# A change to a kernel

A Trainium2 kernel in raw Bass. Each change is traced through the code before it is run; then its result is given, and at the end why.

## The inputs

From the reference program:

~~~python
kernel_name = 'mk_gps_d1_gnn_r8_c06a70'
~~~

The reference program's inputs, by name, type and shape:

~~~text
x: float32 [6250, 512]
src: int32 [100000]
dst: int32 [100000]
L0_gnn_W_src: float32 [512, 512]
L0_gnn_b_src: float32 [512]
L0_gnn_W_dst: float32 [512, 512]
L0_gnn_b_dst: float32 [512]
L0_gnn_W_val: float32 [512, 512]
L0_gnn_b_val: float32 [512]
L0_gnn_attn_l: float32 [8, 64]
L0_gnn_attn_r: float32 [8, 64]
L0_mix_W_qkv: float32 [512, 1536]
L0_mix_random_matrix: float32 [64, 32]
L0_mix_W_out: float32 [512, 512]
L0_mix_b_out: float32 [512]
L0_ffn_Wr: float32 [512, 8]
L0_ffn_W1: float32 [8, 512, 256]
L0_ffn_W2: float32 [8, 256, 512]
~~~

## The kernel

This version passes the check below. Parts that the changes do not touch are left out, as marked.

~~~python
from contextlib import ExitStack
import numpy as np
import concourse.bass as bass
from concourse import mybir
F32 = mybir.dt.float32
I32 = mybir.dt.int32
U16 = mybir.dt.uint16
U32 = mybir.dt.uint32
BF16 = mybir.dt.bfloat16
ALU = mybir.AluOpType
ACT = mybir.ActivationFunctionType
AX = mybir.AxisListType
P = 128
N, D, E = 6250, 512, 100000
H, HF = 8, 64
HD = 32
X, XF = 8, 256
KC = D // P
NT = -(-N // P)
NP = NT * P
CH = 16
CJ = -(-E // (P * CH))
ET = CH * CJ
EP = ET * P
CL = CJ * P
ST = ET + NT - 1
BIG = 1.0e30
ROUND = 1.5 * 2.0 ** 23
NEG_SLOPE = 0.2
LN_EPS = 1e-5
U = 16
SETUP_DMAS, WEIGHT_DMAS, EXPERT_DMAS = 9, 8, 6
assert ST % U == 0 and NT % 2 == 1
SEMAPHORES = (
    "dst_scan_in", "dst_stepped", "el_idx", "el_in0", "el_in1", "el_kept", "el_stored", "ends_tp",
    "er_add", "er_hot", "er_hot_t", "er_mm", "er_split", "er_tp", "ex_exp", "ex_g", "ex_gelu",
    "ex_hmm", "ex_hs", "ex_ht", "ex_htp", "ex_lg", "ex_nmax", "ex_out", "ex_st0", "ex_st1", "ex_tp",
    "ex_x0", "ex_x1", "ex_xn", "ex_xt", "ex_ymm", "experts_in", "fin_st0", "fin_st1", "fold_mm",
    "fold_out", "fold_v", "g_in", "g_mm", "g_out", "ident_ready", "jn_1", "jn_2", "jn_3", "jn_a0",
# ... lines 40 to 42 left out
    "pj_kmin", "pj_kv", "pj_kva", "pj_mv", "pj_mvs", "pj_q", "pj_qexp", "pj_qf", "pj_qmin",
    "pj_st0", "pj_st1", "pj_tp", "pj_v", "pj_vout", "pj_x0", "pj_x1", "pj_xn", "pj_xt", "r_zeroed",
    "row_back", "row_in", "row_v", "sc_mm", "sc_out", "sc_tp", "sc_x0", "sc_x1", "sc_xn", "sc_xt",
    "scan_done", "scan_ends", "scan_v", "setup_in", "sm", "sm_diff", "src_stepped", "st_agg",
    "st_kept", "st_rstd", "st_seen", "st_sqrt", "st_var", "st_x0", "st_x1", "step_idx", "step_mm",
    "step_pv", "tab_begun", "tab_d", "tab_k", "tab_mm", "tab_ready", "tile_out", "tile_sum",
    "tp_el", "tp_el_out", "tp_m", "tp_m_out", "v_set", "weights_in")
def turns(eng, body, n=NT, u=2):
    for j in range(u):
        body(j, j, 0)
    with eng.Fori(1, n // u) as i:
        for j in range(u):
            body(i * u + j, j, i)
    for t in range(n // u * u, n):
        body(t, t % u, t // u)
def wait_past(eng, sem, t, lag):
    if not isinstance(t, int) or t >= lag:
        eng.wait_ge(sem, t + (1 - lag))
def later(t, lag):
    return not isinstance(t, int) or t >= lag
def gps_layer(nc, x, src_cols, dst_cols, dst_rows, w_src, b_src, w_dst, b_dst, w_val, b_val, attn_l,
              attn_r, w_qk_t, w_v, r_mat, w_out, b_out, w_r, w_1, w_2, out):
    el_table = nc.dram_tensor("el_table", (NP, H), F32, kind="Internal").ap()
    v_table = nc.dram_tensor("v_table", (NP, D), F32, kind="Internal").ap()
    x_mix = nc.dram_tensor("x_mix", (NP, D), F32, kind="Internal").ap()
    agg = nc.dram_tensor("agg", (NP, D + H), F32, kind="Internal").ap()
    x_mid = nc.dram_tensor("x_mid", (NP, D), F32, kind="Internal").ap()
    def rows(dram, t):
        return dram[bass.ds(t * P, P), :]
    with ExitStack() as ctx:
        def sb(name, shape, dt=F32):
            return ctx.enter_context(nc.sbuf_tensor(name, shape, dt))
        def sem(name):
            return ctx.enter_context(nc.semaphore(name))
        ident = sb("ident", [P, P])
        ident_b = sb("ident_b", [P, P], BF16)
        col_no = sb("col_no", [P, P])
        ones = sb("ones", [P, P])
        zeros = sb("zeros", [1, D])
        src_of = sb("src_of", [P, ET], I32)
        dst_of = sb("dst_of", [P, ET], I32)
        dst_f = sb("dst_f", [P, ET])
        dst_local = sb("dst_local", [P, ST])
        src_step = sb("src_step", [P, ST], I32)
        el_er = sb("el_er", [P, NT, 2 * H])
        er_parts = sb("er_parts", [P, NT, 3, H], BF16)
        er_rest = sb("er_rest", [P, NT, H])
        k_tab = sb("k_tab", [1, ST], U16)
        d_tab = sb("d_tab", [1, ST], U16)
# ... lines 92 to 95 left out
        small = sb("small", [P, 64])
        ARENA = 41400
        arena = sb("arena", [P, ARENA])
        def at(off, *shape, dt=None):
            n = int(np.prod(shape))
            assert off + n <= ARENA, (off, shape)
            v = arena[:, off:off + n]
            if dt is not None:
                v = v.bitcast(dt)
            if len(shape) == 2:
                v = v.rearrange("p (a b) -> p a b", a=shape[0])
            elif len(shape) == 3:
                v = v.rearrange("p (a b c) -> p a b c", a=shape[0], b=shape[1])
            return v
# ... lines 110 to 140 left out
        s_w = at(0, KC, D)
# ... lines 142 to 149 left out
        s_d = at(13200, ST)
        s_io = at(14200, ST)
        s_last = at(15200, ET)
        d128 = sb("d128", [P, ST])
        qn = [kf.rearrange("p (c t) -> p c t", c=2), ex[:, 1, :].rearrange("p (c t) -> p c t", c=2)]
        o = 0
        vg = at(o, U, D); o += U * D
        pv = at(o, 2, D + H); o += 2 * (D + H)
        hot = at(o, 2, P); o += 2 * P
        fin = at(o, 2, D + H); o += 2 * (D + H)
        assert o <= 2 * CL
        o = 0
# ... lines 162 to 170 left out
        ht = at(o, 2, D); o += 2 * D
        dy = at(o, 2, D); o += 2 * D
        assert o <= ARENA
        hot_b = sb("hot_b", [P, 2, P], BF16)
        hot_t = sb("hot_t", [P, 2, P], BF16)
        idx = sb("idx", [P, U], I32)
        idx_el = sb("idx_el", [P, 2, CH], I32)
        got_el = sb("got_el", [P, 2, CH, H])
        thr = sb("thr", [P, 1])
# ... lines 180 to 200 left out
        er_flat = er_parts[:].rearrange("p t i h -> p (t i h)")
        e_er_flat = e_er.rearrange("p k h -> p (k h)")
        e_el_flat = e_el.rearrange("p k h -> p (k h)")
        bank = [ctx.enter_context(nc.psum_tensor(f"bank{i}", [P, D], F32)) for i in range(7)]
        bank_b = ctx.enter_context(nc.psum_tensor("bank_b", [P, 2 * D], BF16))
        sems = {}
        def s(name):
            if name not in sems:
                sems[name] = sem(name)
            return sems[name]
# ... lines 211 to 214 left out
        def apart(eng, sem_, value):
            if not isinstance(value, int):
                value = eng.to_reg(value)
                eng.wait_ge(s("p_set"), 1)
            eng.wait_ge(sem_, value)
        def by_chunk(w):
            return w.rearrange("(c p) n -> p c n", p=P)
        def bcast(row_ap):
            return row_ap.broadcast_to([P, row_ap.shape[-1]])
        @block.sync
        def _(sp):
            for dst, src in ((src_of[:], src_cols), (dst_of[:], dst_cols), (s_w, by_chunk(w_src)),
                             (s_w2, by_chunk(w_dst)), (s_al, bcast(attn_l)), (s_ar, bcast(attn_r)),
                             (s_bs, bcast(b_src)), (s_bd, bcast(b_dst)),
                             (s_last[0:NT - 1, :].bitcast(I32), dst_cols[P - 1:P, :].broadcast_to([NT - 1, ET]))):
                sp.dma_start(dst, src).then_inc(s("setup_in"), 16)
            def stats(t, slot, r):
                wait_past(sp, s("st_seen"), t, 2)
                sp.dma_start(xs[:, slot, :], rows(x, t)).then_inc(s(f"st_x{slot}"), 16)
            turns(sp, stats)
            sp.wait_ge(s("r_zeroed"), 1)
            for dst, src in ((r_diag[0:HF, 0:HD], r_mat), (r_diag[HF:P, HD:2 * HD], r_mat),
                             (s_wqt, by_chunk(w_qk_t)), (wv, by_chunk(w_val)), (wmv, by_chunk(w_v)),
                             (wo, by_chunk(w_out)), (bv_all, bcast(b_val)), (bo_all, bcast(b_out))):
                sp.dma_start(dst, src).then_inc(s("weights_in"), 16)
            sp.wait_ge(s("st_seen"), NT)
            def scores(t, slot, r):
                wait_past(sp, s("sc_xn"), t, 2)
                sp.dma_start(xs[:, slot, :], rows(x, t)).then_inc(s(f"sc_x{slot}"), 16)
# ... lines 244 to 246 left out
            def proj(t, slot, r):
                wait_past(sp, s("pj_xn"), t, 2)
                sp.dma_start(xs[:, slot, :], rows(x, t)).then_inc(s(f"pj_x{slot}"), 16)
                if later(t, 1):
                    sp.wait_ge(s("pj_vout"), t)
                    sp.dma_start(rows(v_table, t - 1), vs[:, 1 - slot, :]).then_inc(s(f"pj_st{1 - slot}"), 16)
# ... lines 253 to 256 left out
            def mix(t, slot, r):
                wait_past(sp, s("mx_xb"), t, 2)
                sp.dma_start(xs[:, slot, :], rows(x, t)).then_inc(s(f"mx_x{slot}"), 16)
                if later(t, 1):
                    sp.wait_ge(s("mx_out"), t)
                    sp.dma_start(rows(x_mix, t - 1), vs[:, 1 - slot, :]).then_inc(s(f"mx_st{1 - slot}"), 16)
# ... lines 263 to 279 left out
            def join(t, slot, r):
                wait_past(sp, s("jn_x"), t, 2)
                sp.dma_start(da[:, slot, :], rows(agg, t)).then_inc(s(f"jn_a{slot}"), 16)
                sp.dma_start(db[:, slot, :], rows(x_mix, t)).then_inc(s(f"jn_b{slot}"), 16)
                if later(t, 1):
                    sp.wait_ge(s("jn_x"), t)
                    sp.dma_start(rows(x_mid, t - 1), dx[:, 1 - slot, :]).then_inc(s(f"jn_st{1 - slot}"), 16)
# ... lines 287 to 292 left out
            def moe(t, slot, r):
                wait_past(sp, s("ex_out"), t, 2)
                sp.dma_start(dx[:, slot, :], rows(x_mid, t)).then_inc(s(f"ex_x{slot}"), 16)
                if later(t, 1):
                    sp.wait_ge(s("ex_out"), t)
                    sp.dma_start(rows(out, t - 1), dy[:, 1 - slot, :]).then_inc(s(f"ex_st{1 - slot}"), 16)
# ... lines 299 to 304 left out
        def _(pool):
            kw = dict(allow_small_or_imprecise_dtypes=True)
            pool.memset(ident[:], 0.0).then_inc(s("p_set"), 1)
            pool.memset(ones[:], 1.0).then_inc(s("p_set"), 1)
            pool.memset(zeros[:], 0.0).then_inc(s("p_set"), 1)
            pool.wait_ge(s("p_set"), 1)
            pool.affine_select(out=ident[:], in_=ident[:], compare_op=ALU.not_equal, fill=1.0, base=0,
                               pattern=[[-1, P]], channel_multiplier=1).then_inc(s("p_set"), 1)
            pool.iota(col_no[:], [[1, P]], base=0, channel_multiplier=0, **kw).then_inc(s("p_set"), 1)
            pool.iota(thr[:], [[0, 1]], base=P, channel_multiplier=P, **kw).then_inc(s("p_set"), 1)
            pool.iota(s_io, [[1, ST]], base=0, channel_multiplier=0, **kw).then_inc(s("p_set"), 1)
            pool.iota(real_row[:], [[P, NT]], base=0, channel_multiplier=1, **kw).then_inc(s("p_row"), 1)
            pool.wait_ge(s("p_row"), 1)
            pool.tensor_scalar(real_row[:], real_row[:], float(N), None, ALU.is_lt).then_inc(s("p_set"), 1)
            pool.memset(r_diag, 0.0).then_inc(s("r_zeroed"), 1)
            pool.memset(kvt_diag, 0.0).then_inc(s("p_set"), 1)
            pool.memset(ks_diag, 0.0).then_inc(s("p_set"), 1)
            pool.memset(at_acc, 0.0).then_inc(s("p_set"), 1)
            pool.wait_ge(s("setup_in"), SETUP_DMAS * 16)
            pool.wait_ge(s("el_stored"), 16)
            def keep(t, slot, r):
                pool.wait_ge(s(f"el_in{slot}"), (r + 1) * (16 * CH))
                pool.tensor_copy(e_el_flat[:, bass.ds(t * P, P)], got_el[:, slot].rearrange("p c h -> p (c h)"))\
                    .then_inc(s("el_kept"), 1)
            def gather(t, slot, r):
                wait_past(pool, s("el_kept"), t, 2)
                pool.tensor_copy(idx_el[:, slot, :], src_of[:, bass.ds(t * CH, CH)])\
                    .then_inc(s("el_idx"), 1)
                apart(pool, s("el_idx"), t + 1)
                for c in range(CH):
                    pool.indirect_dma_start(got_el[:, slot, c, :], None, el_table,
                                            bass.IndirectOffsetOnAxis(ap=idx_el[:, slot, c:c + 1], axis=0))\
                        .then_inc(s(f"el_in{slot}"), 16)
                if later(t, 1):
                    keep(t - 1, 1 - slot, (r - 1 if slot == 0 else r))
            turns(pool, gather, CJ)
            keep(CJ - 1, (CJ - 1) % 2, (CJ - 1) // 2)
            for name, n in (("pj_st0", NT // 2 + 1), ("pj_st1", NT // 2), ("mx_st0", NT // 2 + 1), ("mx_st1", NT // 2)):
                pool.wait_ge(s(name), 16 * n)
            pool.wait_ge(s("src_stepped"), ST)
            pool.wait_ge(s("p_ready"), 1)
            def values(t, j, r):
                if j % 8 == 0:
                    wait_past(pool, s("step_pv"), t, 9)
                    pool.tensor_copy(idx[:, j:j + 8], src_step[:, bass.ds(t, 8)]).then_inc(s("step_idx"), 1)
                    apart(pool, s("step_idx"), r * (U // 8) + (j // 8 + 1))
                if later(t, U):
                    apart(pool, s("step_pv"), t + (1 - U))
                pool.indirect_dma_start(vg[:, j, :], None, v_table,
                                        bass.IndirectOffsetOnAxis(ap=idx[:, j:j + 1], axis=0))\
                    .then_inc(gathered[j], 16)
            turns(pool, values, ST, U)
        @block.scalar
        def _(act):
            act.wait_ge(s("fold_mm"), KC)
            for c in range(KC):
                act.activation(wqk[:, c, :], bank[c][:], ACT.Copy).then_inc(s("fold_out"), 1)
            act.wait_ge(s("st_var"), 1)
            act.activation(rstd[:], rstd[:], ACT.Sqrt).then_inc(s("st_sqrt"), 1)
            def scores(t, slot, r):
                act.wait_ge(s("sc_tp"), t + 1)
                wait_past(act, s("sc_mm"), t, 2)
                act.activation(xt[:, slot, :], bank[slot][:], ACT.Copy).then_inc(s("sc_xt"), 1)
            turns(act, scores)
            act.wait_ge(s("sc_mm"), NT)
            def proj(t, slot, r):
                act.wait_ge(s("pj_tp"), t + 1)
                wait_past(act, s("pj_q"), t, 2)
                act.activation(xt[:, slot, :], bank[slot][:], ACT.Copy).then_inc(s("pj_xt"), 1)
                act.wait_ge(s("pj_mv"), t + 1)
                act.activation(mv, bank[3][:], ACT.Copy).then_inc(s("pj_mvs"), 1)
                act.wait_ge(s("pj_kmin"), t + 1)
                act.activation(ex[:, 0, :], ex[:, 0, :], ACT.Exp).then_inc(s("pj_kexp"), 1)
                act.wait_ge(s("pj_qmin"), t + 1)
                act.activation(ex[:, 1, :], ex[:, 1, :], ACT.Exp).then_inc(s("pj_qexp"), 1)
            turns(act, proj)
            act.wait_ge(s("g_mm"), 1)
            for c in range(2):
                act.activation(g_mat[:, c, :], bank[c][:], ACT.Copy).then_inc(s("g_out"), 1)
            def expand(t, slot, r):
                k = act.value_load(k_tab[0:1, bass.ds(t, 1)], min_val=0, max_val=ET - 1)
                act.activation(src_step[:, bass.ds(t, 1)], src_of[:, bass.ds(k, 1)], ACT.Copy).then_inc(s("src_stepped"), 1)
                act.wait_ge(s("er_tp"), t + 1)
                wait_past(act, s("er_mm"), t, 2)
                act.activation(hot_t[:, slot, :], bank_b[:, slot * D:slot * D + P], ACT.Copy).then_inc(s("er_hot_t"), 1)
            turns(act, expand, ST)
            for g in range(-(-CJ // 4)):
                n = min(4, CJ - 4 * g)
                act.wait_ge(s("tp_el"), g + 1)
                act.activation(t_el[:, g * D:g * D + n * P], bank[g % 4][:, 0:n * P], ACT.Copy).then_inc(s("tp_el_out"), 1)
            m_flat = e_m.rearrange("p k h -> p (k h)")
            for g in range(-(-CJ // 4)):
                n = min(4, CJ - 4 * g)
                act.wait_ge(s("tp_m"), g + 1)
                act.activation(m_flat[:, 4 * g * P:(4 * g + n) * P], bank[g % 4][:, 0:n * P], ACT.Copy).then_inc(s("tp_m_out"), 1)
            act.wait_ge(s("sm_diff"), 1)
            act.activation(e_el, e_el, ACT.Exp).then_inc(s("p_ready"), 1)
            def finish(t, slot, r):
                act.wait_ge(s("tile_sum"), t + 1)
                if later(t, 2):
                    act.wait_ge(s(f"fin_st{slot}"), r * 16)
                act.activation(fin[:, slot, 0:D], bank[0][:], ACT.Copy)
                act.activation(fin[:, slot, D:D + H], bank[1][:, 0:H], ACT.Copy).then_inc(s("tile_out"), 1)
                act.wait_ge(s("tile_out"), t + 1)
                act.dma_start(rows(agg, t), fin[:, slot, :]).then_inc(s(f"fin_st{slot}"), 16)
# ... lines 410 to 412 left out
            def moe(t, slot, r):
                act.wait_ge(s("ex_tp"), t + 1)
                if later(t, 2):
                    act.wait_ge(s("ex_hmm"), 4 * t - 4)
                act.activation(dt_[:, slot, :], bank[slot][:], ACT.Copy).then_inc(s("ex_xt"), 1)
                act.wait_ge(s("ex_nmax"), t + 1)
                act.activation(pr[:], lg[:], ACT.Exp, bias=nmax[:], accum_out=psum_[:]).then_inc(s("ex_exp"), 1)
                for q in range(4):
                    act.wait_ge(s("ex_hmm"), 4 * t + (q + 1))
                    if q >= 2 or later(t, 1):
                        act.wait_ge(s("ex_htp"), 4 * t + (q - 1))
                    act.activation(hs[:, q % 2, :], bank[2 + q % 2][:], ACT.Gelu).then_inc(s("ex_gelu"), 1)
            turns(act, moe)
        @block.vector
        def _(dve):
            dve.wait_ge(s("p_set"), 11)
            dve.tensor_copy(ident_b[:], ident[:]).then_inc(s("ident_ready"), 1)
            dve.memset(mean_var[:], 0.0).then_inc(s("v_set"), 1)
            dve.wait_ge(s("setup_in"), SETUP_DMAS * 16)
            dve.tensor_copy(dst_f[:], dst_of[:]).then_inc(s("v_set"), 1)
            R_ = NT - 1
            dve.tensor_copy(s_last[0:R_, :], s_last[0:R_, :].bitcast(I32)).then_inc(s("v_set"), 1)
            dve.wait_ge(s("v_set"), 3)
            dve.tensor_scalar(s_d[0:R_, 0:ET], s_last[0:R_, :], thr[0:R_, :], None, ALU.is_lt).then_inc(s("v_set"), 1)
            dve.wait_ge(s("v_set"), 4)
            dve.tensor_reduce(small[0:R_, 0:1], s_d[0:R_, 0:ET], AX.X, ALU.add).then_inc(s("v_set"), 1)
            dve.wait_ge(s("v_set"), 5)
            dve.scalar_tensor_tensor(small[0:R_, 1:2], thr[0:R_, :], 1.0 / P, small[0:R_, 0:1], ALU.mult, ALU.add)\
                .then_inc(s("v_set"), 1)
            dve.wait_ge(s("v_set"), 6)
            dve.tensor_scalar(s_cnt[0:R_, :], s_io[0:R_, :], small[0:R_, 1:2], None, ALU.is_ge).then_inc(s("tab_begun"), 1)
            n = 0
            for w, a, b, lo in ((s_w, s_al, s_bs, 0), (s_w2, s_ar, s_bd, H)):
# ... lines 446 to 483 left out
            def stats(t, slot, r):
                dve.wait_ge(s(f"st_x{slot}"), (r + 1) * 16)
                wait_past(dve, s("st_agg"), t, 1)
                dve.bn_stats(bn[:], xs[:, slot, :]).then_inc(s("st_seen"), 1)
                wait_past(dve, s("st_kept"), t, 1)
                apart(dve, s("st_seen"), t + 1)
                dve.bn_aggr(ag[:], bn[:]).then_inc(s("st_agg"), 1)
                dve.wait_ge(s("st_agg"), t + 1)
                dve.tensor_copy(mv_flat[:, bass.ds(t * 2, 2)], ag[:]).then_inc(s("st_kept"), 1)
# ... lines 493 to 498 left out
            def normed(out_, in_, t):
                return dve.tensor_scalar(out_, in_, mv_flat[:, bass.ds(t * 2, 1)], rstd[:, bass.ds(t, 1)],
                                         ALU.subtract, ALU.mult)
            def score_out(t, slot):
                dve.wait_ge(s("sc_mm"), t + 1)
                dve.tensor_tensor(el_er_flat[:, bass.ds(t * 2 * H, 2 * H)], bank[2 + slot][:, 0:2 * H], blr, ALU.add).then_inc(s("sc_out"), 1)
            def scores(t, slot, r):
                dve.wait_ge(s(f"sc_x{slot}"), (r + 1) * 16)
                wait_past(dve, s("sc_tp"), t, 1)
                normed(xn, xs[:, slot, :], t).then_inc(s("sc_xn"), 1)
                if later(t, 1):
                    score_out(t - 1, 1 - slot)
# ... lines 511 to 515 left out
                dve.tensor_copy(er_parts[:, :, i, :], rest).then_inc(s("er_split"), 1)
                dve.wait_ge(s("er_split"), 2 * i + 1)
                if i < 2:
                    dve.tensor_tensor(er_rest[:], rest, er_parts[:, :, i, :], ALU.subtract).then_inc(s("er_split"), 1)
                    dve.wait_ge(s("er_split"), 2 * i + 2)
            dve.wait_ge(s("weights_in"), WEIGHT_DMAS * 16)
            def kv_add(t):
                dve.wait_ge(s("pj_kv"), t + 1)
                wait_past(dve, s("pj_kva"), t, 1)
                dve.tensor_tensor(at_acc, at_acc, bank[6][:, 0:KC * HF + 2], ALU.add).then_inc(s("pj_kva"), 1)
# ... lines 526 to 567 left out
            def mix(t, slot, r):
# ... lines 569 to 575 left out
                dve.wait_ge(s("mx_norm"), t + 1)
                dve.tensor_scalar(ex[:, 0, :], bank[slot][:, 0:2 * P], 1e-6, None, ALU.add).then_inc(s("mx_n1"), 1)
                dve.wait_ge(s("mx_n1"), t + 1)
                dve.reciprocal(ex[:, 0, :], ex[:, 0, :]).then_inc(s("mx_n2"), 1)
# ... lines 580 to 585 left out
                dve.tensor_tensor(vs[:, slot, :], vs[:, slot, :], bank[2 + slot][:], ALU.add).then_inc(s("mx_out"), 1)
            turns(dve, mix)
            dve.memset(e_er, 0.0).then_inc(s("er_add"), 1)
            def er_add(t, slot):
                k = dve.value_load(k_tab[0:1, bass.ds(t, 1)], min_val=0, max_val=ET - 1)
                dve.wait_ge(s("er_mm"), t + 1)
                dve.wait_ge(s("er_add"), t + 1)
                dve.tensor_tensor(e_er_flat[:, bass.ds(k * H, H)], e_er_flat[:, bass.ds(k * H, H)], bank[slot][:, 0:H],
                                  ALU.add).then_inc(s("er_add"), 1)
            def expand(t, slot, r):
                k = dve.value_load(k_tab[0:1, bass.ds(t, 1)], min_val=0, max_val=ET - 1)
                dve.tensor_tensor(dst_local[:, bass.ds(t, 1)], dst_f[:, bass.ds(k, 1)], d128[:, bass.ds(t, 1)],
                                  ALU.subtract).then_inc(s("dst_stepped"), 1)
                dve.wait_ge(s("dst_stepped"), t + 1)
                wait_past(dve, s("er_tp"), t, 2)
                dve.tensor_scalar(hot_b[:, slot, :], col_no[:], dst_local[:, bass.ds(t, 1)], None, ALU.is_equal)\
                    .then_inc(s("er_hot"), 1)
                if later(t, 1):
                    er_add(t - 1, 1 - slot)
            turns(dve, expand, ST)
            er_add(ST - 1, (ST - 1) % 2)
            dve.wait_ge(s("dst_scan_in"), 16 * CH)
            dve.tensor_tensor(t_pen[:, 1:CL], dst_scan[:, 1:CL], dst_scan[:, 0:CL - 1], ALU.not_equal).then_inc(s("scan_v"), 1)
            dve.tensor_copy(edge_first[:, 0:1], dst_scan[:, 0:1])
            dve.tensor_copy(edge_first[:, 1:2], dst_scan[:, CL - 1:CL])
            dve.memset(t_pen[:, 0:1], 0.0)
            dve.memset(t_pen[:, CL:CL + 1], 0.0).then_inc(s("scan_v"), 1)
            dve.wait_ge(s("scan_v"), 2)
            dve.tensor_scalar(t_pen[:, 1:CL], t_pen[:, 1:CL], -BIG, None, ALU.mult).then_inc(s("scan_v"), 1)
            dve.wait_ge(s("scan_v"), 3)
            dve.wait_ge(s("tp_el_out"), -(-CJ // 4))
            dve.tensor_tensor_scan(t_run, t_pen[:, 0:CL], t_el, -BIG, ALU.add, ALU.max).then_inc(s("scan_v"), 1)
            dve.wait_ge(s("scan_v"), 4)
            dve.tensor_copy(edge_first[:, 2:3], t_run[:, CL - 1:CL]).then_inc(s("scan_ends"), 1)
            def R(i):
                return row[0:1, i, :]
            FIRST, LAST, RUN, CONN, WHOLE, PEN_IN, PEN_W, OUT_, IN_, PEN_INB, PEN_WB = range(11)
            hc = lambda a: a.rearrange("o (h c) -> o h c", c=CH)
            n = 0
            def link(ins):
                nonlocal n
                n += 1
                ins.then_inc(s("row_v"), 1)
                dve.wait_ge(s("row_v"), n)
# ... lines 630 to 647 left out
            dve.tensor_copy(col[:, 0:1], bank[6][:, 0:1]).then_inc(s("scan_v"), 1)
            dve.wait_ge(s("scan_v"), 5)
            dve.tensor_tensor_scan(t_run, t_pen[:, 0:CL], t_el, col[:, 0:1], ALU.add, ALU.max).then_inc(s("scan_v"), 1)
# ... lines 651 to 654 left out
            dve.tensor_copy(edge_first[:, 3:4], t_el[:, 0:1]).then_inc(s("scan_ends"), 1)
# ... lines 656 to 662 left out
            dve.tensor_copy(col[:, 1:2], bank[6][:, 0:1]).then_inc(s("scan_v"), 1)
            dve.wait_ge(s("scan_v"), 8)
            dve.tensor_tensor_scan(t_el[:, ::-1], t_pen[:, 1:CL + 1][:, ::-1], t_run[:, ::-1], col[:, 1:2], ALU.add, ALU.max)\
                .then_inc(s("scan_done"), 1)
            dve.wait_ge(s("er_add"), ST + 1)
            dve.wait_ge(s("el_kept"), CJ)
            dve.tensor_tensor(e_el, e_el, e_er, ALU.add).then_inc(s("sm"), 1)
            dve.wait_ge(s("sm"), 1)
            dve.scalar_tensor_tensor(e_el, e_el, NEG_SLOPE, e_el, ALU.mult, ALU.max).then_inc(s("sm"), 1)
            dve.wait_ge(s("tp_m_out"), -(-CJ // 4))
            dve.tensor_tensor(e_m, e_m, e_er, ALU.add).then_inc(s("sm"), 1)
            dve.wait_ge(s("sm"), 3)
            dve.scalar_tensor_tensor(e_m, e_m, NEG_SLOPE, e_m, ALU.mult, ALU.max).then_inc(s("sm"), 1)
            dve.wait_ge(s("sm"), 4)
            dve.tensor_tensor(e_el, e_el, e_m, ALU.subtract).then_inc(s("sm_diff"), 1)
            dve.wait_ge(s("p_ready"), 1)
            def step(t, j, r):
                k = dve.value_load(k_tab[0:1, bass.ds(t, 1)], min_val=0, max_val=ET - 1)
                b = j % 2
                wait_past(dve, s("step_mm"), t, 2)
                dve.tensor_scalar(hot[:, b, :], col_no[:], dst_local[:, bass.ds(t, 1)], None, ALU.is_equal)
                dve.tensor_copy(pv[:, b, D:D + H], e_el_flat[:, bass.ds(k * H, H)])
                dve.wait_ge(gathered[j], (r + 1) * 16)
                dve.tensor_tensor(pv[:, b, 0:D].rearrange("p (h f) -> p h f", h=H),
                                  vg[:, j, :].rearrange("p (h f) -> p h f", h=H),
                                  e_el_flat[:, bass.ds(k * H, H)].unsqueeze(2).broadcast_to([P, H, HF]),
                                  ALU.mult).then_inc(s("step_pv"), 1)
            turns(dve, step, ST, U)
            def join(t, slot, r):
# ... lines 692 to 696 left out
                dve.tensor_tensor(dn.rearrange("p (h f) -> p h f", h=H), da[:, slot, 0:D].rearrange("p (h f) -> p h f", h=H),
                                  den[:].unsqueeze(2).broadcast_to([P, H, HF]), ALU.mult).then_inc(s("jn_3"), 1)
                dve.wait_ge(s("jn_3"), t + 1)
                dve.wait_ge(s(f"jn_b{slot}"), (r + 1) * 16)
# ... lines 701 to 720 left out
                def link(ins):
                    nonlocal n
                    n += 1
                    ins.then_inc(s("ex_g"), 1)
                    apart(dve, s("ex_g"), t * 10 + n)
# ... lines 726 to 754 left out
        def _(pe):
            def product(dst, pairs, opened=True, closed=True):
                n = len(pairs)
                for i, (a, b) in enumerate(pairs):
                    last = pe.matmul(dst, a, b, start=(opened and i == 0), stop=(closed and i == n - 1))
                return last
            def transposed(dst, src, n=KC):
                for c in range(n):
                    last = pe.transpose(dst[:, c * P:(c + 1) * P], src[:, c * P:(c + 1) * P], ident[:])
                return last
# ... lines 765 to 776 left out
            def scores(t, slot, r):
                pe.wait_ge(s("sc_xn"), t + 1)
                wait_past(pe, s("sc_xt"), t, 2)
                transposed(bank[slot], xn).then_inc(s("sc_tp"), 1)
                pe.wait_ge(s("sc_xt"), t + 1)
                wait_past(pe, s("sc_out"), t, 2)
                product(bank[2 + slot][:, 0:2 * H], [(xt[:, slot, c * P:(c + 1) * P], wlr[:, c, :]) for c in range(KC)])\
                    .then_inc(s("sc_mm"), 1)
            turns(pe, scores)
            pe.wait_ge(s("sc_out"), NT)
            def chunks(slot):
                return [xt[:, slot, c * P:(c + 1) * P] for c in range(KC)]
            def kv(t):
                pe.wait_ge(s("pj_mvs"), t + 1)
                pe.wait_ge(s("pj_kf"), t + 1)
                wait_past(pe, s("pj_kva"), t, 1)
                for j in range(KC):
                    product(bank[6][:, j * HF:(j + 1) * HF], [(mv[:, j * P:(j + 1) * P], kf[:, j * HF:(j + 1) * HF])])
                for c in range(2):
                    last = product(bank[6][:, KC * HF + c:KC * HF + c + 1],
                                   [(kf[:, c * P:(c + 1) * P], real_row[:, bass.ds(t, 1)])])
                last.then_inc(s("pj_kv"), 1)
            def turn_over(t, slot):
                pe.wait_ge(s("pj_xn"), t + 1)
                wait_past(pe, s("pj_xt"), t, 2)
                transposed(bank[slot], xn).then_inc(s("pj_tp"), 1)
# ... lines 803 to 825 left out
            for c in range(2):
                last = product(bank[c][:], [(kvt_diag[:, j, :], wo[:, j, :]) for j in (2 * c, 2 * c + 1)])
            last.then_inc(s("g_mm"), 1)
            pe.wait_ge(s("g_out"), 2)
            def mix(t, slot, r):
                wait_past(pe, s("mx_n1"), t, 2)
                for c in range(2):
                    last = product(bank[slot][:, c * P:(c + 1) * P], [(ks_diag[:, c, :], q_feat[:, c, bass.ds(t * P, P)])])
                last.then_inc(s("mx_norm"), 1)
                pe.wait_ge(s("mx_qn"), t + 1)
                wait_past(pe, s("mx_out"), t, 2)
                product(bank[2 + slot][:], [(qn[slot][:, c, :], g_mat[:, c, :]) for c in range(2)]).then_inc(s("mx_mm"), 1)
            turns(pe, mix)
            def turn_hot(t, slot):
                pe.wait_ge(s("er_hot"), t + 1)
                wait_past(pe, s("er_hot_t"), t, 2)
                pe.transpose(bank_b[:, slot * D:slot * D + P], hot_b[:, slot, :], ident_b[:]).then_inc(s("er_tp"), 1)
            def expand(t, slot, r):
                d = pe.value_load(d_tab[0:1, bass.ds(t, 1)], min_val=0, max_val=NT - 1)
                turn_hot(t, slot)
                pe.wait_ge(s("er_hot_t"), t + 1)
                if later(t, 2):
                    pe.wait_ge(s("er_add"), t)
                product(bank[slot][:, 0:H], [(hot_t[:, slot, :], er_flat[:, bass.ds(d * 3 * H + i * H, H)])
                                             for i in range(3)]).then_inc(s("er_mm"), 1)
            pe.wait_ge(s("mx_out"), NT)
            turns(pe, expand, ST)
            pe.wait_ge(s("er_add"), ST + 1)
            pe.wait_ge(s("el_kept"), CJ)
            for g in range(-(-CJ // 4)):
                if g >= 4:
                    pe.wait_ge(s("tp_el_out"), g - 3)
                for i in range(min(4, CJ - 4 * g)):
                    last = pe.transpose(bank[g % 4][:, i * P:(i + 1) * P], e_el_flat[:, (4 * g + i) * P:(4 * g + i + 1) * P], ident[:])
                last.then_inc(s("tp_el"), 1)
            pe.wait_ge(s("scan_ends"), 1)
            for i in range(3):
                last = pe.transpose(bank[5][0:1, i * P:(i + 1) * P], edge_first[:, i:i + 1], ident[:])
            last.then_inc(s("ends_tp"), 1)
            in_row = row[0:1, 11, :]
            pe.wait_ge(s("row_in"), 1)
            product(bank[6][:, 0:1], [(in_row, ones[0:1, 0:1])]).then_inc(s("row_back"), 1)
            pe.wait_ge(s("scan_ends"), 2)
            pe.transpose(bank[5][0:1, 0:P], edge_first[:, 3:4], ident[:]).then_inc(s("ends_tp"), 1)
# ... lines 870 to 873 left out
            for g in range(-(-CJ // 4)):
                if g >= 4:
                    pe.wait_ge(s("tp_m_out"), g - 3)
                for i in range(min(4, CJ - 4 * g)):
                    last = pe.transpose(bank[g % 4][:, i * P:(i + 1) * P], t_el[:, (4 * g + i) * P:(4 * g + i + 1) * P], ident[:])
                last.then_inc(s("tp_m"), 1)
            pe.wait_ge(s("tp_m_out"), -(-CJ // 4))
            def empty(opened, closed):
                pe.matmul(bank[0][:], zeros[0:1, 0:P], zeros[0:1, :], start=opened, stop=closed)
                return pe.matmul(bank[1][:, 0:H], zeros[0:1, 0:P], zeros[0:1, 0:H], start=opened, stop=closed)
            def step(t, j, r):
                turn = pe.value_load(turn_tab[0:1, bass.ds(t, 1)], min_val=0, max_val=NT)
                pe.wait_ge(s("step_pv"), t + 1)
                pe.matmul(bank[0][:], hot[:, j % 2, :], pv[:, j % 2, 0:D], start=False, stop=False)
                pe.matmul(bank[1][:, 0:H], hot[:, j % 2, :], pv[:, j % 2, D:D + H], start=False, stop=False)\
                    .then_inc(s("step_mm"), 1)
                with pe.If(turn):
                    empty(False, True).then_inc(s("tile_sum"), 1)
                    pe.wait_ge(s("tile_out"), turn)
                    empty(True, False)
# ... lines 894 to 906 left out
                def hidden(q):
                    if q >= 2 or later(t, 1):
                        pe.wait_ge(s("ex_gelu"), 4 * t + (q - 1))
                    product(bank[2 + q % 2][:], [(a, w1[:, c, q * D:(q + 1) * D]) for c, a in enumerate(xc)])\
                        .then_inc(s("ex_hmm"), 1)
                def turned(q):
                    pe.wait_ge(s("ex_hs"), 4 * t + (q + 1))
                    if q >= 1 or later(t, 1):
                        pe.wait_ge(s("ex_ht"), 4 * t + q)
                    transposed(bank[4], hs[:, q % 2, :]).then_inc(s("ex_htp"), 1)
                def summed(q):
                    pe.wait_ge(s("ex_ht"), 4 * t + (q + 1))
                    if q == 0:
                        wait_past(pe, s("ex_out"), t, 1)
                    product(bank[5][:], [(ht[:, q % 2, c * P:(c + 1) * P], w2[:, 4 * q + c, :]) for c in range(KC)],
                            opened=(q == 0), closed=(q == 3)).then_inc(s("ex_ymm"), 1)
# ... lines 923 to 932 left out
_OUT = (NP, D)
def kernel(**inputs):
# ... lines 935 to 938 left out
    def padded(a, n):
        b = _np.zeros((n,) + a.shape[1:], a.dtype)
        b[:a.shape[0]] = a
        return b
    a = {k: _np.ascontiguousarray(v) for k, v in inputs.items()}
    def columns(edges):
        return edges.reshape(CH, CJ, P).transpose(2, 1, 0).reshape(P, ET)
    src = padded(a["src"], EP)
    dst = _np.full((EP,), 2 * NP, a["dst"].dtype)
# ... lines 948 to 963 left out
    for name, v in laid.items():
        v = _np.ascontiguousarray(v)
        arrays[f"in_{name}"] = v
        args[name] = nc.dram_tensor(f"in_{name}", v.shape, _mybir.dt.from_np(v.dtype), kind="ExternalInput").ap()
    args["out"] = nc.dram_tensor("out_0", _OUT, _mybir.dt.float32, kind="ExternalOutput").ap()
# ... lines 969 to 972 left out
~~~

## The check

Each version is built for the chip and then run in the instruction-level simulator with its race detector on. The run must end, and the outputs must be finite and agree with the reference within bounds. A version can fail by a data race, a semaphore race, a deadlock, NaN or inf, wrong values, a read of memory that it has not written, or a refusal by the build. The simulator fills memory that was never written with NaN and refuses most reads of bytes that still belong to an earlier tile.

## Change 1, to the kernel above

~~~diff
--- before.py
+++ after.py
@@ -29,11 +29,13 @@
 NEG_SLOPE = 0.2
 LN_EPS = 1e-5
 U = 16
+G = 4
+SG = ST // G
 SETUP_DMAS, WEIGHT_DMAS, EXPERT_DMAS = 9, 8, 6
-assert ST % U == 0 and NT % 2 == 1
+assert ST % U == 0 and SG % 2 == 0 and U % G == 0 and NT % 2 == 1
 SEMAPHORES = (
     "dst_scan_in", "dst_stepped", "el_idx", "el_in0", "el_in1", "el_kept", "el_stored", "ends_tp",
-    "er_add", "er_hot", "er_hot_t", "er_mm", "er_split", "er_tp", "ex_exp", "ex_g", "ex_gelu",
+    "er_add", "er_hot", "er_hot_t", "er_mm", "er_got", "er_split", "er_tp", "ex_exp", "ex_g", "ex_gelu",
     "ex_hmm", "ex_hs", "ex_ht", "ex_htp", "ex_lg", "ex_nmax", "ex_out", "ex_st0", "ex_st1", "ex_tp",
     "ex_x0", "ex_x1", "ex_xn", "ex_xt", "ex_ymm", "experts_in", "fin_st0", "fin_st1", "fold_mm",
     "fold_out", "fold_v", "g_in", "g_mm", "g_out", "ident_ready", "jn_1", "jn_2", "jn_3", "jn_a0",
@@ -43,7 +45,7 @@
     "pj_kmin", "pj_kv", "pj_kva", "pj_mv", "pj_mvs", "pj_q", "pj_qexp", "pj_qf", "pj_qmin",
     "pj_st0", "pj_st1", "pj_tp", "pj_v", "pj_vout", "pj_x0", "pj_x1", "pj_xn", "pj_xt", "r_zeroed",
     "row_back", "row_in", "row_v", "sc_mm", "sc_out", "sc_tp", "sc_x0", "sc_x1", "sc_xn", "sc_xt",
-    "scan_done", "scan_ends", "scan_v", "setup_in", "sm", "sm_diff", "src_stepped", "st_agg",
+    "scan_done", "scan_ends", "scan_v", "setup_in", "sm", "sm_diff", "ends_stepped", "st_agg",
     "st_kept", "st_rstd", "st_seen", "st_sqrt", "st_var", "st_x0", "st_x1", "step_idx", "step_mm",
     "step_pv", "tab_begun", "tab_d", "tab_k", "tab_mm", "tab_ready", "tile_out", "tile_sum",
     "tp_el", "tp_el_out", "tp_m", "tp_m_out", "v_set", "weights_in")
@@ -78,12 +80,10 @@
         ident_b = sb("ident_b", [P, P], BF16)
         col_no = sb("col_no", [P, P])
         ones = sb("ones", [P, P])
-        zeros = sb("zeros", [1, D])
-        src_of = sb("src_of", [P, ET], I32)
-        dst_of = sb("dst_of", [P, ET], I32)
-        dst_f = sb("dst_f", [P, ET])
+        zeros = sb("zeros", [1, D], BF16)
+        ends_of = sb("ends_of", [P, 2, ET], I32)
+        ends_step = sb("ends_step", [P, 2, ST], I32)
         dst_local = sb("dst_local", [P, ST])
-        src_step = sb("src_step", [P, ST], I32)
         el_er = sb("el_er", [P, NT, 2 * H])
         er_parts = sb("er_parts", [P, NT, 3, H], BF16)
         er_rest = sb("er_rest", [P, NT, H])
@@ -154,8 +154,8 @@
         qn = [kf.rearrange("p (c t) -> p c t", c=2), ex[:, 1, :].rearrange("p (c t) -> p c t", c=2)]
         o = 0
         vg = at(o, U, D); o += U * D
-        pv = at(o, 2, D + H); o += 2 * (D + H)
-        hot = at(o, 2, P); o += 2 * P
+        pv = at(o, G, D + H); o += G * (D + H)
+        hot = at(o, 2, G, P); o += 2 * G * P
         fin = at(o, 2, D + H); o += 2 * (D + H)
         assert o <= 2 * CL
         o = 0
@@ -171,8 +171,9 @@
         ht = at(o, 2, D); o += 2 * D
         dy = at(o, 2, D); o += 2 * D
         assert o <= ARENA
-        hot_b = sb("hot_b", [P, 2, P], BF16)
-        hot_t = sb("hot_t", [P, 2, P], BF16)
+        hot_b = sb("hot_b", [P, 2, G, P], BF16)
+        hot_t = sb("hot_t", [P, 2, G * P], BF16)
+        er_got = sb("er_got", [P, G, H])
         idx = sb("idx", [P, U], I32)
         idx_el = sb("idx_el", [P, 2, CH], I32)
         got_el = sb("got_el", [P, 2, CH, H])
@@ -223,7 +224,7 @@
             return row_ap.broadcast_to([P, row_ap.shape[-1]])
         @block.sync
         def _(sp):
-            for dst, src in ((src_of[:], src_cols), (dst_of[:], dst_cols), (s_w, by_chunk(w_src)),
+            for dst, src in ((ends_of[:, 0, :], src_cols), (ends_of[:, 1, :], dst_cols), (s_w, by_chunk(w_src)),
                              (s_w2, by_chunk(w_dst)), (s_al, bcast(attn_l)), (s_ar, bcast(attn_r)),
                              (s_bs, bcast(b_src)), (s_bd, bcast(b_dst)),
                              (s_last[0:NT - 1, :].bitcast(I32), dst_cols[P - 1:P, :].broadcast_to([NT - 1, ET]))):
@@ -328,7 +329,7 @@
                     .then_inc(s("el_kept"), 1)
             def gather(t, slot, r):
                 wait_past(pool, s("el_kept"), t, 2)
-                pool.tensor_copy(idx_el[:, slot, :], src_of[:, bass.ds(t * CH, CH)])\
+                pool.tensor_copy(idx_el[:, slot, :], ends_of[:, 0, bass.ds(t * CH, CH)])\
                     .then_inc(s("el_idx"), 1)
                 apart(pool, s("el_idx"), t + 1)
                 for c in range(CH):
@@ -341,12 +342,12 @@
             keep(CJ - 1, (CJ - 1) % 2, (CJ - 1) // 2)
             for name, n in (("pj_st0", NT // 2 + 1), ("pj_st1", NT // 2), ("mx_st0", NT // 2 + 1), ("mx_st1", NT // 2)):
                 pool.wait_ge(s(name), 16 * n)
-            pool.wait_ge(s("src_stepped"), ST)
+            pool.wait_ge(s("ends_stepped"), SG)
             pool.wait_ge(s("p_ready"), 1)
             def values(t, j, r):
                 if j % 8 == 0:
                     wait_past(pool, s("step_pv"), t, 9)
-                    pool.tensor_copy(idx[:, j:j + 8], src_step[:, bass.ds(t, 8)]).then_inc(s("step_idx"), 1)
+                    pool.tensor_copy(idx[:, j:j + 8], ends_step[:, 0, bass.ds(t, 8)]).then_inc(s("step_idx"), 1)
                     apart(pool, s("step_idx"), r * (U // 8) + (j // 8 + 1))
                 if later(t, U):
                     apart(pool, s("step_pv"), t + (1 - U))
@@ -381,13 +382,20 @@
             act.wait_ge(s("g_mm"), 1)
             for c in range(2):
                 act.activation(g_mat[:, c, :], bank[c][:], ACT.Copy).then_inc(s("g_out"), 1)
-            def expand(t, slot, r):
-                k = act.value_load(k_tab[0:1, bass.ds(t, 1)], min_val=0, max_val=ET - 1)
-                act.activation(src_step[:, bass.ds(t, 1)], src_of[:, bass.ds(k, 1)], ACT.Copy).then_inc(s("src_stepped"), 1)
-                act.wait_ge(s("er_tp"), t + 1)
-                wait_past(act, s("er_mm"), t, 2)
-                act.activation(hot_t[:, slot, :], bank_b[:, slot * D:slot * D + P], ACT.Copy).then_inc(s("er_hot_t"), 1)
-            turns(act, expand, ST)
+            def keep_hot(g, slot):
+                act.wait_ge(s("er_tp"), g + 1)
+                wait_past(act, s("er_mm"), g, 2)
+                act.activation(hot_t[:, slot, :], bank_b[:, slot * D:slot * D + G * P], ACT.Copy)\
+                    .then_inc(s("er_hot_t"), 1)
+            def expand(g, slot, r):
+                for i in range(G):
+                    k = act.value_load(k_tab[0:1, bass.ds(g * G + i, 1)], min_val=0, max_val=ET - 1)
+                    last = act.activation(ends_step[:, :, bass.ds(g * G + i, 1)], ends_of[:, :, bass.ds(k, 1)], ACT.Copy)
+                last.then_inc(s("ends_stepped"), 1)
+                if later(g, 1):
+                    keep_hot(g - 1, 1 - slot)
+            turns(act, expand, SG)
+            keep_hot(SG - 1, 1)
             for g in range(-(-CJ // 4)):
                 n = min(4, CJ - 4 * g)
                 act.wait_ge(s("tp_el"), g + 1)
@@ -429,17 +437,16 @@
             dve.tensor_copy(ident_b[:], ident[:]).then_inc(s("ident_ready"), 1)
             dve.memset(mean_var[:], 0.0).then_inc(s("v_set"), 1)
             dve.wait_ge(s("setup_in"), SETUP_DMAS * 16)
-            dve.tensor_copy(dst_f[:], dst_of[:]).then_inc(s("v_set"), 1)
             R_ = NT - 1
             dve.tensor_copy(s_last[0:R_, :], s_last[0:R_, :].bitcast(I32)).then_inc(s("v_set"), 1)
+            dve.wait_ge(s("v_set"), 2)
+            dve.tensor_scalar(s_d[0:R_, 0:ET], s_last[0:R_, :], thr[0:R_, :], None, ALU.is_lt).then_inc(s("v_set"), 1)
             dve.wait_ge(s("v_set"), 3)
-            dve.tensor_scalar(s_d[0:R_, 0:ET], s_last[0:R_, :], thr[0:R_, :], None, ALU.is_lt).then_inc(s("v_set"), 1)
+            dve.tensor_reduce(small[0:R_, 0:1], s_d[0:R_, 0:ET], AX.X, ALU.add).then_inc(s("v_set"), 1)
             dve.wait_ge(s("v_set"), 4)
-            dve.tensor_reduce(small[0:R_, 0:1], s_d[0:R_, 0:ET], AX.X, ALU.add).then_inc(s("v_set"), 1)
-            dve.wait_ge(s("v_set"), 5)
             dve.scalar_tensor_tensor(small[0:R_, 1:2], thr[0:R_, :], 1.0 / P, small[0:R_, 0:1], ALU.mult, ALU.add)\
                 .then_inc(s("v_set"), 1)
-            dve.wait_ge(s("v_set"), 6)
+            dve.wait_ge(s("v_set"), 5)
             dve.tensor_scalar(s_cnt[0:R_, :], s_io[0:R_, :], small[0:R_, 1:2], None, ALU.is_ge).then_inc(s("tab_begun"), 1)
             n = 0
             for w, a, b, lo in ((s_w, s_al, s_bs, 0), (s_w2, s_ar, s_bd, H)):
@@ -586,24 +593,31 @@
                 dve.tensor_tensor(vs[:, slot, :], vs[:, slot, :], bank[2 + slot][:], ALU.add).then_inc(s("mx_out"), 1)
             turns(dve, mix)
             dve.memset(e_er, 0.0).then_inc(s("er_add"), 1)
-            def er_add(t, slot):
-                k = dve.value_load(k_tab[0:1, bass.ds(t, 1)], min_val=0, max_val=ET - 1)
-                dve.wait_ge(s("er_mm"), t + 1)
-                dve.wait_ge(s("er_add"), t + 1)
-                dve.tensor_tensor(e_er_flat[:, bass.ds(k * H, H)], e_er_flat[:, bass.ds(k * H, H)], bank[slot][:, 0:H],
-                                  ALU.add).then_inc(s("er_add"), 1)
-            def expand(t, slot, r):
-                k = dve.value_load(k_tab[0:1, bass.ds(t, 1)], min_val=0, max_val=ET - 1)
-                dve.tensor_tensor(dst_local[:, bass.ds(t, 1)], dst_f[:, bass.ds(k, 1)], d128[:, bass.ds(t, 1)],
-                                  ALU.subtract).then_inc(s("dst_stepped"), 1)
-                dve.wait_ge(s("dst_stepped"), t + 1)
-                wait_past(dve, s("er_tp"), t, 2)
-                dve.tensor_scalar(hot_b[:, slot, :], col_no[:], dst_local[:, bass.ds(t, 1)], None, ALU.is_equal)\
+            def er_add(g, slot):
+                dve.wait_ge(s("er_mm"), g + 1)
+                wait_past(dve, s("er_add"), g * G, 0)
+                dve.tensor_reduce(er_got[:], bank[slot][:, 0:G * 3 * H].rearrange("p (g i h) -> p g h i", g=G, i=3),
+                                  AX.X, ALU.add).then_inc(s("er_got"), 1)
+                dve.wait_ge(s("er_got"), g + 1)
+                for i in range(G):
+                    k = dve.value_load(k_tab[0:1, bass.ds(g * G + i, 1)], min_val=0, max_val=ET - 1)
+                    dve.wait_ge(s("er_add"), g * G + (i + 1))
+                    dve.tensor_tensor(e_er_flat[:, bass.ds(k * H, H)], e_er_flat[:, bass.ds(k * H, H)], er_got[:, i, :],
+                                      ALU.add).then_inc(s("er_add"), 1)
+            def expand(g, slot, r):
+                dve.wait_ge(s("ends_stepped"), g + 1)
+                dve.tensor_tensor(dst_local[:, bass.ds(g * G, G)], ends_step[:, 1, bass.ds(g * G, G)],
+                                  d128[:, bass.ds(g * G, G)], ALU.subtract).then_inc(s("dst_stepped"), 1)
+                dve.wait_ge(s("dst_stepped"), g + 1)
+                wait_past(dve, s("er_tp"), g, 2)
+                dve.tensor_tensor(hot_b[:, slot], col_no[:].unsqueeze(1).broadcast_to([P, G, P]),
+                                  dst_local[:, bass.ds(g * G, G)].unsqueeze(2).broadcast_to([P, G, P]), ALU.is_equal)\
                     .then_inc(s("er_hot"), 1)
-                if later(t, 1):
-                    er_add(t - 1, 1 - slot)
-            turns(dve, expand, ST)
-            er_add(ST - 1, (ST - 1) % 2)
+                if later(g, 2):
+                    er_add(g - 2, slot)
+            turns(dve, expand, SG)
+            for g in (SG - 2, SG - 1):
+                er_add(g, g % 2)
             dve.wait_ge(s("dst_scan_in"), 16 * CH)
             dve.tensor_tensor(t_pen[:, 1:CL], dst_scan[:, 1:CL], dst_scan[:, 0:CL - 1], ALU.not_equal).then_inc(s("scan_v"), 1)
             dve.tensor_copy(edge_first[:, 0:1], dst_scan[:, 0:1])
@@ -677,10 +691,13 @@
             dve.tensor_tensor(e_el, e_el, e_m, ALU.subtract).then_inc(s("sm_diff"), 1)
             dve.wait_ge(s("p_ready"), 1)
             def step(t, j, r):
+                if j % G == 0:
+                    wait_past(dve, s("step_mm"), t, 2 * G - (G - 1))
+                    dve.tensor_tensor(hot[:, j // G % 2], col_no[:].unsqueeze(1).broadcast_to([P, G, P]),
+                                      dst_local[:, bass.ds(t, G)].unsqueeze(2).broadcast_to([P, G, P]), ALU.is_equal)
                 k = dve.value_load(k_tab[0:1, bass.ds(t, 1)], min_val=0, max_val=ET - 1)
-                b = j % 2
-                wait_past(dve, s("step_mm"), t, 2)
-                dve.tensor_scalar(hot[:, b, :], col_no[:], dst_local[:, bass.ds(t, 1)], None, ALU.is_equal)
+                b = j % G
+                wait_past(dve, s("step_mm"), t, G)
                 dve.tensor_copy(pv[:, b, D:D + H], e_el_flat[:, bass.ds(k * H, H)])
                 dve.wait_ge(gathered[j], (r + 1) * 16)
                 dve.tensor_tensor(pv[:, b, 0:D].rearrange("p (h f) -> p h f", h=H),
@@ -836,20 +853,25 @@
                 wait_past(pe, s("mx_out"), t, 2)
                 product(bank[2 + slot][:], [(qn[slot][:, c, :], g_mat[:, c, :]) for c in range(2)]).then_inc(s("mx_mm"), 1)
             turns(pe, mix)
-            def turn_hot(t, slot):
-                pe.wait_ge(s("er_hot"), t + 1)
-                wait_past(pe, s("er_hot_t"), t, 2)
-                pe.transpose(bank_b[:, slot * D:slot * D + P], hot_b[:, slot, :], ident_b[:]).then_inc(s("er_tp"), 1)
-            def expand(t, slot, r):
-                d = pe.value_load(d_tab[0:1, bass.ds(t, 1)], min_val=0, max_val=NT - 1)
-                turn_hot(t, slot)
-                pe.wait_ge(s("er_hot_t"), t + 1)
-                if later(t, 2):
-                    pe.wait_ge(s("er_add"), t)
-                product(bank[slot][:, 0:H], [(hot_t[:, slot, :], er_flat[:, bass.ds(d * 3 * H + i * H, H)])
-                                             for i in range(3)]).then_inc(s("er_mm"), 1)
+            def er_of(g, slot):
+                pe.wait_ge(s("er_hot_t"), g + 1)
+                wait_past(pe, s("er_got"), g, 2)
+                for i in range(G):
+                    d = pe.value_load(d_tab[0:1, bass.ds(g * G + i, 1)], min_val=0, max_val=NT - 1)
+                    last = product(bank[slot][:, i * 3 * H:(i + 1) * 3 * H],
+                                   [(hot_t[:, slot, i * P:(i + 1) * P], er_flat[:, bass.ds(d * 3 * H, 3 * H)])])
+                last.then_inc(s("er_mm"), 1)
+            def expand(g, slot, r):
+                pe.wait_ge(s("er_hot"), g + 1)
+                wait_past(pe, s("er_hot_t"), g, 2)
+                for i in range(G):
+                    last = pe.transpose(bank_b[:, slot * D + i * P:slot * D + (i + 1) * P], hot_b[:, slot, i, :], ident_b[:])
+                last.then_inc(s("er_tp"), 1)
+                if later(g, 1):
+                    er_of(g - 1, 1 - slot)
             pe.wait_ge(s("mx_out"), NT)
-            turns(pe, expand, ST)
+            turns(pe, expand, SG)
+            er_of(SG - 1, 1)
             pe.wait_ge(s("er_add"), ST + 1)
             pe.wait_ge(s("el_kept"), CJ)
             for g in range(-(-CJ // 4)):
@@ -884,8 +906,8 @@
             def step(t, j, r):
                 turn = pe.value_load(turn_tab[0:1, bass.ds(t, 1)], min_val=0, max_val=NT)
                 pe.wait_ge(s("step_pv"), t + 1)
-                pe.matmul(bank[0][:], hot[:, j % 2, :], pv[:, j % 2, 0:D], start=False, stop=False)
-                pe.matmul(bank[1][:, 0:H], hot[:, j % 2, :], pv[:, j % 2, D:D + H], start=False, stop=False)\
+                pe.matmul(bank[0][:], hot[:, j // G % 2, j % G, :], pv[:, j % G, 0:D], start=False, stop=False)
+                pe.matmul(bank[1][:, 0:H], hot[:, j // G % 2, j % G, :], pv[:, j % G, D:D + H], start=False, stop=False)\
                     .then_inc(s("step_mm"), 1)
                 with pe.If(turn):
                     empty(False, True).then_inc(s("tile_sum"), 1)
~~~

### Trace

1. Hunks in the diff's order.
 - Constants: G = 4, SG = 832/4 = 208.
 - Semaphores: `er_got` and `ends_stepped` are added, `src_stepped` goes.
 - Buffers: `zeros` becomes BF16; `ends_of` [P,2,784] and `ends_step` [P,2,832] replace src/dst buffers; `pv` gets 4 slots and `hot` 2x4; `hot_b` is [P,2,4,128], `hot_t` [P,2,512], `er_got` [P,4,8].
 - Sync and Pool: renamed operands; Pool's wait for `src_stepped` at ST becomes one for `ends_stepped` at SG.
 - Scalar: `expand` copies four columns, then `keep_hot(g - 1)` copies from `bank_b`.
 - Vector: one `v_set` increment goes; `er_add`, `expand` and `step` work by groups.
 - PE: `er_of` and `expand` by groups, `bank_b` and `bank[0..1]`; `step` takes new indices.

2. Sizes. ET = 784, ST = 832, CL = 6272. The step region holds 8192 + 2080 + 1024 + 1040 = 12336 columns, under 2·CL = 12544, so its assert holds. SBUF outside the arena grows by 192 − 1024 + 1536 + 1536 + 128 = 2368 bytes; several allocations are left out, so the total cannot be formed.

3. Do the `v_set` waits still count right? The increments are memset 1, `s_last` copy 2, compare 3, reduce 4, scalar_tensor_tensor 5. The waits of 2, 3, 4 and 5 each stand after the producer they need. Waits in lines 446 to 483 are left out and not judged.

4. Who writes `ends_of[:, 1, :]` before Scalar reads it? The sync DMA does, under `setup_in`. Scalar reaches `expand` after `g_mm`, which lies behind the Vector engine's wait for all nine setup DMAs. The copy takes [P,2,1] int32 to int32, with values up to 12544, exact in fp32.

5. Are the new Vector operands legal? `dst_local` subtracts fp32 `d128` from int32 `ends_step`; the Trainium skill's VectorE page says integer operands are converted and exact below 2^24. Both inputs start at partition 0, as they do for the broadcast compare. The reduce reads one PSUM tensor, 96 columns viewed as [P,4,8,3], into [P,4,8]. The shapes agree.

6. Can `step` overwrite `hot` or `pv` early? At t = 8, `wait_past(dve, s("step_mm"), t, 2 * G - (G - 1))` waits for 4: steps 0 to 3, the previous users of slot 0, are done. At t = 400 it waits for 396, covering steps 392 to 395. At t = 828 it waits for 824. For `pv`, t = 4 waits for 1 and t = 831 waits for 828, so step t − 4 has finished. The `hot` write has no increment, but `step_pv` rides on a later instruction of the same FIFO engine. These reuses hold.

7. Does the grouped `er_add` count right? After the memset `er_add` is 1. Group 0 waits for 1, then its four adds wait for 1, 2, 3, 4. Group 100 begins at 401; group 207 begins at 829 and ends at 833 = ST + 1. `er_got` is rewritten only after the previous group's adds. PE reuses `bank[slot]` after `er_got` reaches g − 1, meaning that group g − 2 was reduced.

8. Can the three-engine pipeline lock up? For g = 2, Vector waits for `ends_stepped` 3 and `er_tp` 1, issues `er_hot` 3, then `er_add(0)` waits for `er_mm` 1. PE gives that in `expand(1)` from `er_of(0)`, which needs `keep_hot(0)`, run by Scalar in its own `expand(1)`. At the end Scalar runs `keep_hot(207, 1)`, PE `er_of(207, 1)` and Vector groups 206 and 207. No cycle shows.

9. Is `bank_b` safe? It is `psum_tensor("bank_b", [P, 2 * D], BF16)`: 1024 × 2 bytes = 2048 bytes per partition, exactly one PSUM bank. Slots 0 and 1 are its two 1 KiB halves, not separate banks.
 In the earlier code PE did `turn_hot(t)` and then `pe.wait_ge(s("er_hot_t"), t + 1)` before going on. The Scalar read of t was therefore finished before transpose t + 1 was issued.

10. The new PE order, by hand:
 - `expand(0)`: `er_hot` 1, four transposes into columns 0 to 511, `er_tp` = 1; no `er_of`.
 - `expand(1)`: `pe.wait_ge(s("er_hot"), 2)`; `wait_past(pe, s("er_hot_t"), g, 2)` gives no wait at g = 1; four transposes into columns 512 to 1023; only then `er_of(0)` waits for `er_hot_t` 1.
 - Scalar: `expand(0)` steps, `expand(1)` steps and `ends_stepped` 2, then `keep_hot(0)`, which waits for `er_tp` 1 and reads columns 0 to 511.
 So transposes 1 and the read of half 0 touch one bank, with no `er_hot_t` wait between them.

11. Could another wait order them? `er_hot` 2 comes from Vector's `expand(1)`, which needs `ends_stepped` 2. Scalar raises that before `keep_hot(0)`, not after it. Vector's wait on `er_tp` starts at g = 2 and comes from PE itself. In the other direction, `er_tp` 1 rises after group 0's transposes, so it does not hold Scalar until group 1's are done. Neither direction is ordered.

12. A middle trip: at g = 100 PE waits for `er_hot` 101 and `er_hot_t` 99, so `keep_hot(98)` is finished. It then writes half 0. `keep_hot(99)` needs `er_tp` 100, already raised, and `er_mm` 98, and reads half 1. PE waits for `er_hot_t` 100 only inside `er_of(99)`, after the transposes. At g = 207 the same holds for `keep_hot(206)`. The lag of 2 protects bytes of a half but not the bank.

13. Does a disjoint half excuse it? All 128 partitions are used on both sides, so every quadrant is shared. The Trainium skill's PSUM page says that TensorE writes and ScalarE reads of one bank and quadrant collide even at disjoint columns, that hardware does not arbitrate, and that guarding must go by bank and quadrant. The access is therefore a bank conflict.

14. Remaining places. `er_of` writes four closed regions of 24 columns in a bank; each is a single matmul, so clearing other regions' bits loses no sum. The bf16 `zeros` feeds both operands of `empty`. `values` keeps its counts, since `step_pv` still rises once per step.

15. Weighing. Addresses, counts and slot reuse hold in the printed lines. The fault met first is the unordered pair of PE transposes of group g and the Scalar copy of group g − 1 in the one bank of `bank_b`, from g = 1 through 207. The lack of order is certain; overlap in time is likely, since Scalar starts that copy around the time Vector builds the next group. The forecast is a PSUM bank conflict reported as a race; the remaining doubt is timing and the unseen space total.

Verdict before the run: it fails with a data race (chance of passing: 14 in 100).

### Result

The version failed with a data race.

~~~text
PsumBankConflict: PSUM bank conflict (core 0): PE WRITE(bank_b) and the earlier Activation READ(bank_b) both use PSUM bank 7, partitions 0-31, and nothing orders them: the earlier instruction is Activation instruction #261 and engine PE is only synchronized with Activation instructions through #260.
Prior Instruction I-1129 : ACT Activation wait:S[er_tp]>=1 out=[dt.bfloat16@hot_t_set:[[1024, 128], [1, 512]]] in=[dt.bfloat16@bank_b_set:[[1024, 128], [1, 512]], 0, 1, 0] func=ActivationFunctionType.Copy  update:S[er_hot_t]++1
Current Instruction I-4302 :  PE Matmult wait:S[er_hot]>=2 out=[dt.bfloat16@bank_b_set+512:[[1024, 128], [1, 128]]] in=[dt.bfloat16@ident_b_set:[[128, 128], [1, 128]], dt.bfloat16@hot_b_set+512:[[1024, 128], [1, 128]]] start_tensor_calc=True stop_tensor_calc=True is_transpose=True tile_size=(128, 128) tile_position=(0, 0) 
~~~

## Trying a fix

Step 10 found it: the PE write at `bank_b` offset 512 waits only for `er_hot` 2, while Activation #261 is the copy behind `er_tp` 1, both in PSUM bank 7. The repair must hold each group's transposes until `er_hot_t` reaches g; no spare bank exists.

~~~diff
--- before.py
+++ after.py
@@ -864,5 +864,5 @@
             def expand(g, slot, r):
                 pe.wait_ge(s("er_hot"), g + 1)
-                wait_past(pe, s("er_hot_t"), g, 2)
+                wait_past(pe, s("er_hot_t"), g, 1)
                 for i in range(G):
                     last = pe.transpose(bank_b[:, slot * D + i * P:slot * D + (i + 1) * P], hot_b[:, slot, i, :], ident_b[:])
~~~

With lag 1, transposes of group g wait for `er_hot_t` g, so the copy of group g − 1 has finished; `er_tp` already orders the other direction. No lockup is expected: `keep_hot(g - 1)` needs `er_tp` g and `er_mm` g − 2, both raised before PE reaches `expand(g)`. Sizes and counts stay. The main risk is a later fault that the first stop hid, in `er_of`, the grouped `step` or the bf16 `zeros`. Chance of passing: 86 in 100.

The patched version passed the check.

The run confirms that the wait for `er_hot_t` at g closes the race in the simulator; the patched version was not run on a chip. It cures the fault and keeps the grouping, but gives up overlap between group g's transposes and the copy of group g − 1. "no spare bank exists" is false, and so is the "must" resting on it: all eight banks are allocated, yet the printed `expand` stretch leaves `bank[2]` to `bank[6]` unused, so by the printed lines moving one slot there, through a bf16 view, should also separate the two accesses.

## Why change 1 failed

Deciding rule: two engines on one bank and quadrant need an order even at disjoint columns. It comes from the Trainium skill's PSUM page, and the checker applies it.

The passing kernel had both slots in the same bank, but PE waited for `er_hot_t` at t + 1 right after each transpose. A chip would be harmed wherever the accesses overlap, since the page measured errors and wrong reads; this kernel on a chip is not run.

The trace in hindsight. The forecast was right, by the right cause. Steps 9, 10 and 11 decided it and hold: the two slots share one bank, the hand run at g = 1 names the very pair in the message, and no other wait orders them. Step 3 left the waits in the left-out lines 446 to 483 unjudged and said so; step 2 left the SBUF total open, and step 15's view that overlap is likely was a guess about timing. The failing run settles that the build accepts the version and that the missing order alone is enough for the checker. The patched version, with the other hunks unchanged, settles the operand, count and deadlock doubts for the simulator, though no hunk was tested alone.

To carry over. When a change lets a producer run one group ahead over a double buffer in PSUM, check that the slots lie in different banks or quadrants, or that a wait orders the two engines' accesses; a slot-lag wait that protects the bytes does not order two engines that share a bank and quadrant.
